# A change to a kernel

A Trainium2 kernel in raw Bass. Each change is traced through the code before it is run; then its result is given, and at the end why.

## The inputs

The reference program's inputs, by name, type and shape:

~~~text
dense_ctx: float32 [1024, 16]
ids: int32 [1024, 32]
tbl_0: float32 [1250, 64]
tbl_1: float32 [125000, 64]
tbl_2: float32 [1250, 64]
tbl_3: float32 [12500, 64]
tbl_4: float32 [12500, 64]
tbl_5: float32 [12500, 64]
tbl_6: float32 [1000, 64]
tbl_7: float32 [1250, 64]
tbl_8: float32 [125000, 64]
tbl_9: float32 [125000, 64]
tbl_10: float32 [1250, 64]
tbl_11: float32 [1000, 64]
tbl_12: float32 [1250, 64]
tbl_13: float32 [12500, 64]
tbl_14: float32 [1000, 64]
tbl_15: float32 [1250, 64]
tbl_16: float32 [1250, 64]
tbl_17: float32 [1000, 64]
tbl_18: float32 [12500, 64]
tbl_19: float32 [1000, 64]
tbl_20: float32 [1000, 64]
tbl_21: float32 [12500, 64]
tbl_22: float32 [1250, 64]
tbl_23: float32 [12500, 64]
tbl_24: float32 [1000, 64]
tbl_25: float32 [1250, 64]
tbl_26: float32 [1250, 64]
tbl_27: float32 [1000, 64]
tbl_28: float32 [1250, 64]
tbl_29: float32 [1250, 64]
tbl_30: float32 [1250, 64]
tbl_31: float32 [1250, 64]
W_top1: float32 [208, 512]
b_top1: float32 [512]
W_top2: float32 [512, 256]
b_top2: float32 [256]
W_top3: float32 [256, 1]
L0_rec_W0: float32 [128, 1024]
L0_rec_b0: float32 [128]
L0_rec_W1: float32 [128, 2048]
L0_rec_b1: float32 [128]
~~~

## The kernel

This version passes the check below.

~~~python
from contextlib import ExitStack
import concourse.bass as bass
from concourse import mybir
F32 = mybir.dt.float32
F32R = mybir.dt.float32r
I32 = mybir.dt.int32
ALU = mybir.AluOpType
ACT = mybir.ActivationFunctionType
AX = mybir.AxisListType
P = 128
B = 1024
F = 32
D = 64
O = 128
H = O // 2
DENSE = 16
H1, H2 = 512, 256
BC = B // P
DPC = 4
C = DPC * P
GPB = D // DPC
T = BC * GPB
SHIFTS = F // 2
SLOTS = [("L1", 0), ("L0", 0), ("L0", 1), ("L1", 1), ("L1", 2),
         ("L1", 3), ("L1", 4), ("L1", 5), ("L1", 6), ("L1", 7)]
NS = len(SLOTS)
LAG = 4
LOW_LAG = 2
NZ = 5
PLAIN = 12
LATE = 5
WHO_FIRST = "VNVNVNVNVN"
WHO = "VGGGVGGGVG"
SPREAD_FROM = PLAIN + 2
SPREAD_DMAS = 4
S_SQUARE = 1
S_STAGE = 3
S_STAGE_LOW = 2
S_TURN = 6
S_QUAD = 8
S_OUT1 = LAG - 1
S_L0_LAST = SLOTS.index(("L0", 1))
S_OUT0 = S_L0_LAST + LAG
def slots_of(t):
    if isinstance(t, int) and t < -1:
        return []
    if isinstance(t, int) and t < 0:
        return [s for s in range(NS) if SLOTS[s][0] == "L0"]
    if isinstance(t, int) and t == T - 1:
        return [s for s in range(NS) if SLOTS[s][0] == "L1"]
    return list(range(NS))
def who(t, s, first):
    return (WHO_FIRST if (t < PLAIN if isinstance(t, int) else first) else WHO)[s]
def spread(t, s, first):
    return s == 0 and (t >= SPREAD_FROM if isinstance(t, int) else not first)
def count(which, t, s, first):
    if isinstance(t, int):
        return sum(who(u, v, None) in which for u in range(-1, t + 1) for v in slots_of(u) if u < t or v <= s)
    t0 = 0 if first else PLAIN
    each = sum(w in which for w in (WHO_FIRST if first else WHO))
    return t * each + (count(which, t0, s, None) - t0 * each)
def cin_tower(nc, dense, ids, tables, w0, b0, w1, b1, wt1, bt1, wt2, bt2, wt3, x_rows, out):
    ctx = ExitStack()
    with ctx:
        def sb(name, shape, dt=F32):
            return ctx.enter_context(nc.sbuf_tensor(name, shape, dt))
        def ps(name, shape):
            return ctx.enter_context(nc.psum_tensor(name, shape, F32))
        def sem(name):
            return ctx.enter_context(nc.semaphore(name))
        emb = sb("emb", [P, BC * F, D])
        ids_sb = sb("ids_sb", [P, BC, F], I32)
        stage = sb("stage", [P, DPC, 2, 2, F], F32R)
        xhl0 = sb("xhl0", [P, C], F32R)
        xhl1 = sb("xhl1", [P, 2, C], F32R)
        x4 = sb("x4", [P, C])
        sq_r = sb("sq_r", [P, C], F32R)
        z = sb("z", [P, NZ, 2, C])
        z_hi = sb("z_hi", [P, NZ, 2, C], F32R)
        z_lo = sb("z_lo", [P, NZ, 2, C], F32R)
        hid2 = sb("hid2", [P, 2, C])
        direct = sb("direct", [P, C])
        rel1 = sb("rel1", [P, 2, C])
        acc0 = sb("acc0", [P, BC, C // 2])
        acc1 = sb("acc1", [P, BC, C // 2])
        ident = sb("ident", [P, P])
        ident_r = sb("ident_r", [P, P], F32R)
        sel_r = sb("sel_r", [P, F, H], F32R)
        rot_r = sb("rot_r", [P, SHIFTS, F], F32R)
        rep_r = sb("rep_r", [P, 4, F], F32R)
        w0_t = sb("w0_t", [P, SHIFTS // 4, O])
        w0_hi = sb("w0_hi", [P, SHIFTS // 4, O], F32R)
        w0_lo = sb("w0_lo", [P, SHIFTS // 4, O], F32R)
        w1_hi = sb("w1_hi", [P, F // 2, O], F32R)
        w1_lo = sb("w1_lo", [P, F // 2, O], F32R)
        w0_sq = sb("w0_sq", [P, O])
        w0_sq_r = sb("w0_sq_r", [P, O], F32R)
        w1_t = sb("w1_t", [P, F // 2, O])
        b0_sb = sb("b0_sb", [P, 1])
        b1_sb = sb("b1_sb", [P, 1])
        wt3_sb = sb("wt3_sb", [P, H2 // P])
        bt1_sb = sb("bt1_sb", [P, H1 // P])
        bt2_sb = sb("bt2_sb", [P, H2 // P])
        wt1a = sb("wt1a", [P, H1])
        scr = z[:, :, :, :].rearrange("p a b c -> p (a b c)")
        w0_sb, w0_sym = scr[:, 0:F * F], scr[:, F * F:2 * F * F]
        w0_pair = scr[:, 2 * F * F:2 * F * F + SHIFTS * F].rearrange("p (s i) -> p s i", i=F)
        w0_diag = scr[:, 3 * F * F:3 * F * F + P].rearrange("p (r i) -> p r i", i=F)
        fold = scr[:, 4 * F * F:4 * F * F + 2 * F]
        w1_sb = acc1[:, :, :].rearrange("p a b -> p (a b)")
        w1_mh = acc0[:, :, :].rearrange("p a b -> p (a b)")
        x_spread = w1_t[:, 0:2 * C // O, :].rearrange("p a b -> p (a b)").rearrange("p (a c) -> p a c", c=C)
        top = emb[:, :, :].rearrange("p a d -> p (a d)")
        feat_a, feat_b = top[:, 0:B], top[:, B:2 * B]
        h1_sb = top[:, 2 * B:2 * B + 4 * B].rearrange("p (k b) -> p k b", b=B)
        h2_sb = top[:, 6 * B:8 * B].rearrange("p (k b) -> p k b", b=B)
        y_sb = top[0:1, 8 * B:9 * B]
        odd_feat = top[:, 9 * B:10 * B]
        off = LATE * F * D
        wt1b = top[:, off:off + H1]
        off += H1
        wt2_sb = top[:, off:off + H1 // P * H2].rearrange("p (k n) -> p k n", n=H2)
        off += H1 // P * H2
        dense_sb = top[:, off:off + BC * DENSE].rearrange("p (c f) -> p c f", f=DENSE)
        pair = [ps(f"pair{i}", [P, 2, C]) for i in range(2)]
        p_out1 = ps("p_out1", [P, 2, C])
        p_out0 = ps("p_out0", [P, C])
        p_x = ps("p_x", [P, C])
        ids_loaded = sem("ids_loaded")
        w_loaded = sem("w_loaded")
        top_loaded = sem("top_loaded")
        gathered = [sem(f"gathered{i}") for i in range(BC)]
        emb_ready = sem("emb_ready")
        pool_made = sem("pool_made")
        ident_ready = sem("ident_ready")
        consts_ready = sem("consts_ready")
        w0_added = sem("w0_added")
        w0_folded = sem("w0_folded")
        w_turned = sem("w_turned")
        w_copied = sem("w_copied")
        acc_cleared = sem("acc_cleared")
        hi_staged = sem("hi_staged")
        w_split = sem("w_split")
        sq_ready = sem("sq_ready")
        zh_ready = sem("zh_ready")
        zl_vector = sem("zl_vector")
        zl_pool = sem("zl_pool")
        staged = sem("staged")
        transposed = sem("transposed")
        xhl0_ready = sem("xhl0_ready")
        xhl1_ready = sem("xhl1_ready")
        squared = sem("squared")
        quad_ready = sem("quad_ready")
        x4_ready = sem("x4_ready")
        x_rows_stored = sem("x_rows_stored")
        x_spread_loaded = sem("x_spread_loaded")
        selected = sem("selected")
        z_ready = sem("z_ready")
        contracted = sem("contracted")
        out0_ready = sem("out0_ready")
        hid_ready = sem("hid_ready")
        direct_ready = sem("direct_ready")
        direct_used = sem("direct_used")
        rel1_ready = sem("rel1_ready")
        rel1_used = sem("rel1_used")
        odd_summed = sem("odd_summed")
        dense_turned = sem("dense_turned")
        feat_cleared = sem("feat_cleared")
        feat_ready = sem("feat_ready")
        dense_ready = sem("dense_ready")
        top_mm = sem("top_mm")
        top_act = sem("top_act")
        stored = sem("stored")
        block = ctx.enter_context(nc.Block())
        def steps(eng, step):
            for t in (-2, -1, 0, 1):
                step(t)
            with eng.Fori(1, PLAIN // 2, 1) as i:
                step(2 * i, 0, True)
                step(2 * i + 1, 1, True)
            step(PLAIN)
            step(PLAIN + 1)
            with eng.Fori(PLAIN // 2 + 1, T // 2 - 1, 1) as i:
                step(2 * i, 0, False)
                step(2 * i + 1, 1, False)
            step(T - 2)
            step(T - 1)
        def has(t, k):
            return not isinstance(t, int) or 0 <= t + k < T
        BATCHES = [1, 4, 4, 4, 4, 4]
        TOP_ACTS = 2 * (H1 // P) + 2 * (H2 // P) + 2
        def turned(n):
            return pair[n % 2][:, 0, :]
        TOP_BANKS = [pair[0][:, 0, :], pair[0][:, 1, :], pair[1][:, 0, :], pair[1][:, 1, :]]
        def top_bank(n):
            return TOP_BANKS[n % 4]
        def pos(t, s):
            if isinstance(t, int):
                return count("NVG", t, s, None) - 1
            return t * NS + (pos(0, s))
        def at(t, p, s, n):
            return pos(t, s) % n if isinstance(t, int) else (p * NS + pos(0, s)) % n
        def lagged(t, p, first, n, lag):
            slots = slots_of(t)
            if n >= lag:
                return t, p, first, slots[n - lag]
            if isinstance(t, int) and t < 1:
                before = [(u, u % 2, None, s) for u in range(0, t) for s in slots_of(u)]
                k = len(before) - lag + n
                return before[k] if k >= 0 else None
            return t - 1, 1 - p, first, NS - lag + n
        def rest(t, lag):
            return [(t, t % 2, None, s) for s in slots_of(t)[-lag:]] if t in (-1, T - 1) else []
        W_LOADS = 4
        TOP_LOADS = 8
        def stage_low(eng, t):
            eng.wait_ge(hi_staged, t + 1)
            src = emb[:, bass.ds((t // GPB) * F, F), bass.ds((t % GPB) * DPC, DPC)].rearrange("p f d -> p d f")
            eng.tensor_tensor(stage[:, :, :, 1, :], src.unsqueeze(2).to_broadcast([P, DPC, 2, F]),
                              stage[:, :, :, 0, :], ALU.subtract).then_inc(staged, 1)
        @block.sync
        def _(sp):
            sp.dma_start(ids_sb[:, :, :], ids.rearrange("(c p) f -> p c f", p=P)).then_inc(ids_loaded, 16)
            sp.dma_start(w0_sb, w0).then_inc(w_loaded, 16)
            sp.dma_start(w1_sb, w1).then_inc(w_loaded, 16)
            sp.dma_start(b0_sb[:, :], b0.rearrange("(p a) -> p a", a=1)).then_inc(w_loaded, 16)
            sp.dma_start(b1_sb[:, :], b1.rearrange("(p a) -> p a", a=1)).then_inc(w_loaded, 16)
            sp.wait_ge(feat_cleared, 1)
            sp.dma_start(wt1a[0:DENSE, :], wt1[O + H:O + H + DENSE, :]).then_inc(top_loaded, 16)
            sp.dma_start(wt1a[H:P, :], wt1[0:H, :]).then_inc(top_loaded, 16)
            sp.dma_start(wt3_sb[:, :], wt3.rearrange("(k p) n -> p (k n)", p=P),
                         allow_slow_non_contiguous=True).then_inc(top_loaded, 16)
            sp.dma_start(bt1_sb[:, :], bt1.rearrange("(k p) -> p k", p=P),
                         allow_slow_non_contiguous=True).then_inc(top_loaded, 16)
            sp.dma_start(bt2_sb[:, :], bt2.rearrange("(k p) -> p k", p=P),
                         allow_slow_non_contiguous=True).then_inc(top_loaded, 16)
            def load_spread(t):
                n = t - SPREAD_FROM
                sp.wait_ge(x4_ready, t + 1)
                if not isinstance(t, int):
                    sp.wait_ge(x_spread_loaded, 16 * SPREAD_DMAS * n)
                sp.dma_start(x_rows, x4[0:4, :]).then_inc(x_rows_stored, 16)
                sp.wait_ge(x_rows_stored, 16 * (n + 1))
                if isinstance(t, int):
                    sp.wait_ge(contracted, pos(PLAIN - 1, NS - 1) + 1)
                else:
                    sp.wait_ge(z_ready, pos(t - 1, 0) + 1)
                for m in range(SPREAD_DMAS):
                    sp.dma_start(x_spread[(m % 2) * H:(m % 2 + 1) * H, m // 2, :],
                                 x_rows[m, :].partition_broadcast(H)).then_inc(x_spread_loaded, 16)
            load_spread(SPREAD_FROM)
            with sp.Fori(SPREAD_FROM + 1, T, 1) as t:
                load_spread(t)
            sp.wait_ge(staged, (LATE + 1) * GPB)
            sp.dma_start(wt1b[:, :], wt1[H:H + O, :]).then_inc(top_loaded, 16)
            sp.dma_start(wt2_sb[:, :, :], wt2.rearrange("(k p) n -> p k n", p=P)).then_inc(top_loaded, 16)
            sp.dma_start(dense_sb[:, :, :], dense.rearrange("(c p) f -> p c f", p=P)).then_inc(top_loaded, 16)
            sp.wait_ge(top_act, TOP_ACTS)
            sp.dma_start(out.rearrange("b a -> a b"), y_sb).then_inc(stored, 16)
            sp.wait_ge(stored, 16)
        @block.gpsimd
        def _(pool):
            def gather(c, fields):
                for f in fields:
                    pool.indirect_dma_start(
                        emb[:, c * F + f, :], None, tables[f],
                        bass.IndirectOffsetOnAxis(ap=ids_sb[:, c, f:f + 1], axis=0),
                    ).then_inc(gathered[c], 16)
            EARLY = 3
            made = [0]
            def after(ins):
                made[0] += 1
                ins.then_inc(pool_made, 1)
                pool.wait_ge(pool_made, made[0])
            after(pool.memset(ident[:, :], 0.0))
            pool.affine_select(out=ident[:, :], in_=ident[:, :], compare_op=ALU.not_equal, fill=1.0, base=0,
                               pattern=[[-1, P]], channel_multiplier=1).then_inc(ident_ready, 1)
            after(pool.memset(fold[:, :], 0.0))
            for base in range(F, -P, -F):
                after(pool.affine_select(out=fold[:, :], in_=fold[:, :], compare_op=ALU.not_equal, fill=1.0,
                                         base=base, pattern=[[-1, 2 * F]], channel_multiplier=1))
            pool.tensor_copy(fold[:, 0:1], fold[:, 0:1]).then_inc(ident_ready, 1)
            pool.wait_ge(ids_loaded, 16)
            gather(0, range(F))
            for c in range(BC):
                if c + 1 < BC:
                    gather(c + 1, range(EARLY))
                pool.wait_ge(gathered[c], 16 * F)
                pool.sem_inc(emb_ready, 1)
                if c + 1 < BC:
                    gather(c + 1, range(EARLY, F))
            def low_part(t, p, first, s):
                if who(t, s, first) != "G":
                    return
                pool.wait_ge(zh_ready, count("VG", t, s, first))
                buf = at(t, p, s, NZ)
                pool.tensor_tensor(z_lo[:, buf, :, :], z[:, buf, :, :], z_hi[:, buf, :, :],
                                   ALU.subtract).then_inc(zl_pool, 1)
            def step(t, p=None, first=None):
                p = t % 2 if p is None else p
                for s in range(NS):
                    if s in slots_of(t):
                        low_part(t, p, first, s)
                    if s == S_STAGE_LOW and has(t, 2):
                        stage_low(pool, t + 2)
            step(PLAIN)
            step(PLAIN + 1)
            with pool.Fori(PLAIN // 2 + 1, T // 2 - 1, 1) as i:
                step(2 * i, 0, False)
                step(2 * i + 1, 1, False)
            pool.wait_ge(staged, GPB)
            pool.memset(feat_a[:, :], 0.0).then_inc(feat_cleared, 1)
            step(T - 2)
            step(T - 1)
        @block.scalar
        def _(act):
            act.wait_ge(w_loaded, 16 * W_LOADS)
            for n in range(len(BATCHES)):
                act.wait_ge(w_turned, n + 1)
                width = BATCHES[n] * O
                if n == 0:
                    full, high = w0_sq[:, :], w0_sq_r[:, :]
                elif n == 1:
                    full, high = (w[:, :, :].rearrange("p a b -> p (a b)") for w in (w0_t, w0_hi))
                else:
                    full, high = (w[:, 4 * (n - 2):4 * (n - 1), :].rearrange("p a b -> p (a b)")
                                  for w in (w1_t, w1_hi))
                nc.scalar.copy(full, turned(n)[:, 0:width]).then_inc(w_copied, 1)
                nc.scalar.copy(high, turned(n)[:, 0:width]).then_inc(w_copied, 1)
            def stage_high(t):
                act.wait_ge(emb_ready, t // GPB + 1)
                if not isinstance(t, int) or t > 0:
                    act.wait_ge(transposed, t)
                src = emb[:, bass.ds((t // GPB) * F, F), bass.ds((t % GPB) * DPC, DPC)].rearrange("p f d -> p d f")
                nc.scalar.copy(stage[:, :, :, 0, :],
                               src.unsqueeze(2).to_broadcast([P, DPC, 2, F])).then_inc(hi_staged, 1)
            def copy_xhl0(t):
                act.wait_ge(transposed, t + 1)
                if not isinstance(t, int) or t > 0:
                    act.wait_ge(selected, pos(t - 2, S_L0_LAST) + 1)
                nc.scalar.copy(xhl0[:, :], p_x[:, :]).then_inc(xhl0_ready, 1)
            def copy_xhl1(t, p):
                act.wait_ge(xhl0_ready, t + 1)
                if not isinstance(t, int) or t > 1:
                    act.wait_ge(selected, pos(t - 2, NS - 1) + 1)
                nc.scalar.copy(xhl1[:, p, :], xhl0[:, :]).then_inc(xhl1_ready, 1)
            def copy_x4(t, first):
                act.wait_ge(quad_ready, t + 1)
                if not isinstance(t, int) or t > 0:
                    act.wait_ge(z_ready, pos(t - 2, S_L0_LAST) + 1)
                if spread(t - 1, 0, first):
                    act.wait_ge(x_rows_stored, 16 * (t - SPREAD_FROM))
                nc.scalar.copy(x4[:, :], p_x[:, :]).then_inc(x4_ready, 1)
                act.wait_ge(x4_ready, t + 1)
                nc.scalar.activation(p_x[:, :], p_x[:, :], ACT.Square).then_inc(squared, 1)
            def square_high(t):
                act.wait_ge(squared, 2 * t + 1)
                if not isinstance(t, int) or t > 0:
                    act.wait_ge(out0_ready, t)
                nc.scalar.copy(sq_r[:, :], p_x[:, :]).then_inc(squared, 1)
            def relu_out0(t, p):
                act.wait_ge(out0_ready, t + 1)
                if not isinstance(t, int) or t > 1:
                    act.wait_ge(z_ready, pos(t - 2, NS - 1) + 1)
                nc.scalar.activation(hid2[0:H, p, :], p_out0[0:H, :], ACT.Relu,
                                     bias=b0_sb[0:H, :]).then_inc(hid_ready, 1)
                nc.scalar.activation(hid2[H:P, p, :], p_out0[0:H, :], ACT.Relu,
                                     bias=b0_sb[0:H, :]).then_inc(hid_ready, 1)
            def relu_direct(t, p):
                if not isinstance(t, int) or t > 1:
                    act.wait_ge(direct_used, t - p)
                rows = slice(0, H) if p else slice(H, P)
                nc.scalar.activation(direct[rows, :], p_out0[H:P, :], ACT.Relu,
                                     bias=b0_sb[H:P, :]).then_inc(direct_ready, 1)
            def relu_out1(t, p):
                act.wait_ge(contracted, pos(t, NS - 1) + 1)
                if not isinstance(t, int) or t > 1:
                    act.wait_ge(rel1_used, 2 * (t - 1))
                nc.scalar.activation(rel1[:, p, :], p_out1[:, p, :], ACT.Relu,
                                     bias=b1_sb[:, :]).then_inc(rel1_ready, 1)
            def high_part(t, p, first, s):
                if who(t, s, first) == "N":
                    return
                act.wait_ge(z_ready, pos(t, s) + 1)
                if not isinstance(t, int) or pos(t, s) >= NZ:
                    act.wait_ge(contracted, pos(t, s) + 1 - NZ)
                buf = at(t, p, s, NZ)
                nc.scalar.copy(z_hi[:, buf, :, :], z[:, buf, :, :]).then_inc(zh_ready, 1)
            def step(t, p=None, first=None):
                p = t % 2 if p is None else p
                for s in range(NS):
                    if s in slots_of(t):
                        high_part(t, p, first, s)
                    if s == 0 and has(t, 0):
                        relu_direct(t, p)
                    if s == S_SQUARE and has(t, 1):
                        square_high(t + 1)
                    if s == 2 and has(t, 1):
                        copy_xhl1(t + 1, 1 - p)
                    if s == S_STAGE and has(t, 2):
                        stage_high(t + 2)
                    if s == S_OUT1 and has(t, -1):
                        relu_out1(t - 1, 1 - p)
                    if s == S_TURN and has(t, 2):
                        copy_xhl0(t + 2)
                    if s == S_OUT0 + 1 and has(t, 1):
                        relu_out0(t + 1, 1 - p)
                    if s == S_QUAD + 1 and has(t, 2):
                        copy_x4(t + 2, first)
            steps(act, step)
            relu_out1(T - 1, (T - 1) % 2)
            done = 0
            act.wait_ge(top_loaded, 16 * TOP_LOADS)
            act.wait_ge(feat_cleared, 2)
            for half in range(2):
                act.wait_ge(dense_turned, half + 1)
                nc.scalar.copy(feat_a[0:DENSE, half * C:(half + 1) * C],
                               p_out0[0:DENSE, :] if half == 0 else p_x[0:DENSE, :]).then_inc(dense_ready, 1)
            for half in range(2):
                cols = slice(half * C, (half + 1) * C)
                for k in range(H1 // P):
                    done += 1
                    act.wait_ge(top_mm, done)
                    nc.scalar.activation(h1_sb[:, k, cols], top_bank(done - 1), ACT.Relu,
                                         bias=bt1_sb[:, k:k + 1]).then_inc(top_act, 1)
            for half in range(2):
                cols = slice(half * C, (half + 1) * C)
                for k in range(H2 // P):
                    done += 1
                    act.wait_ge(top_mm, done)
                    nc.scalar.activation(h2_sb[:, k, cols], top_bank(done - 1), ACT.Relu,
                                         bias=bt2_sb[:, k:k + 1]).then_inc(top_act, 1)
            for half in range(2):
                done += 1
                act.wait_ge(top_mm, done)
                nc.scalar.copy(y_sb[:, half * C:(half + 1) * C],
                               top_bank(done - 1)[0:1, :]).then_inc(top_act, 1)
        EARLIER, LAST = slice(0, BC - 1), slice(BC - 1, BC)
        @block.vector
        def _(dve):
            nc.vector.memset(wt1a[:, :], 0.0).then_inc(feat_cleared, 1)
            dve.wait_ge(ident_ready, 2)
            nc.vector.tensor_copy(ident_r[:, :], ident[:, :])
            nc.vector.tensor_copy(sel_r[:, :, :], fold[:, 0:F].unsqueeze(2).to_broadcast([P, F, H]))
            for s in range(SHIFTS):
                nc.vector.tensor_copy(rot_r[:, s, :], fold[:, s + 1:s + 1 + F])
            nc.vector.tensor_copy(rep_r[:, :, :],
                                  fold[:, 0:F].unsqueeze(1).to_broadcast([P, 4, F])).then_inc(consts_ready, 1)
            dve.wait_ge(w_loaded, 16 * W_LOADS)
            v = w0_sb.rearrange("p (i j) -> p i j", j=F)
            nc.vector.tensor_tensor(w0_sym.rearrange("p (i j) -> p i j", j=F), v,
                                    w0_sb.rearrange("p (i j) -> p j i", j=F), ALU.add).then_inc(w0_added, 1)
            nc.vector.tensor_copy(w1_mh.rearrange("p (m h) -> p m h", h=H),
                                  w1_sb.rearrange("p (h m) -> p m h", m=F))
            for r in range(4):
                nc.vector.tensor_scalar(w0_diag[:, r, :], w0_sb[:, 0:F * F:F + 1], 1.0, None, ALU.mult)
            dve.wait_ge(w0_added, 1)
            for s in range(1, SHIFTS + 1):
                scale = 0.5 if s == SHIFTS else 1.0
                split = F - s
                nc.vector.tensor_scalar(w0_pair[:, s - 1, 0:split], w0_sym[:, s:s + (F + 1) * (split - 1) + 1:F + 1],
                                        scale, None, ALU.mult)
                start = (F + 1) * split + s - F
                last = nc.vector.tensor_scalar(w0_pair[:, s - 1, split:F],
                                               w0_sym[:, start:start + (F + 1) * (s - 1) + 1:F + 1],
                                               scale, None, ALU.mult)
            last.then_inc(w0_folded, 1)
            for n in range(len(BATCHES)):
                dve.wait_ge(w_copied, 2 * (n + 1))
                if n == 0:
                    for q in (1, 3):
                        rows = slice(q * F, (q + 1) * F)
                        last = nc.vector.tensor_tensor(w0_sq_r[rows, :], w0_sq[rows, :], w0_sq_r[rows, :],
                                                       ALU.subtract)
                elif n == 1:
                    last = nc.vector.tensor_tensor(w0_lo[:, :, :], w0_t[:, :, :], w0_hi[:, :, :], ALU.subtract)
                else:
                    k = slice(4 * (n - 2), 4 * (n - 1))
                    last = nc.vector.tensor_tensor(w1_lo[:, k, :], w1_t[:, k, :], w1_hi[:, k, :], ALU.subtract)
                last.then_inc(w_split, 1)
            def squares_low(t):
                dve.wait_ge(squared, 2 * (t + 1))
                nc.vector.tensor_tensor(sq_r[H:P, :], p_x[H:P, :], sq_r[H:P, :], ALU.subtract).then_inc(sq_ready, 1)
            def multiply(t, p, first, s, other):
                g = pos(t, s)
                if spread(t, s, first):
                    rows = x_spread
                    dve.wait_ge(x_spread_loaded, 16 * SPREAD_DMAS * (t - SPREAD_FROM + 1))
                else:
                    rows = pair[at(t, p, s, 2)]
                    dve.wait_ge(selected, g + 1)
                if not isinstance(t, int) or g >= NZ:
                    dve.wait_ge(contracted, g + 1 - NZ)
                nc.vector.tensor_tensor(z[:, at(t, p, s, NZ), :, :], rows[:, :, :],
                                        other.unsqueeze(1).to_broadcast([P, 2, C]),
                                        ALU.mult).then_inc(z_ready, 1)
            def low_part(entry, a):
                if entry is None or who(entry[0], entry[3], entry[2]) != "V":
                    return
                t, p, first, s = entry
                dve.wait_ge(zh_ready, count("VG", t, s, first))
                buf = at(t, p, s, NZ)
                nc.vector.tensor_tensor(z_lo[:, buf, a, :], z[:, buf, a, :], z_hi[:, buf, a, :],
                                        ALU.subtract).then_inc(zl_vector, 1)
            def add_up(t, before, acc, src, used):
                for half in range(2):
                    if half or not isinstance(t, int) or before > 0:
                        dve.wait_ge(used, before + half)
                    dst = acc[:, bass.ds(t // GPB, 1), :]
                    nc.vector.tensor_tensor(dst, dst, src[:, half * (C // 2):(half + 1) * (C // 2)].unsqueeze(1),
                                            ALU.add).then_inc(used, 1)
            def add_direct(t):
                dve.wait_ge(direct_ready, t + 1)
                add_up(t, t - 1, acc0, direct, direct_used)
            def add_rel1(t, p):
                dve.wait_ge(rel1_ready, t + 1)
                add_up(t, 2 * t, acc1, rel1[:, p, :], rel1_used)
            def dim_sums(dst, acc, groups):
                return nc.vector.tensor_reduce(dst[:, groups.start * P:groups.stop * P].rearrange("p (c b) -> p c b", b=P),
                                               acc[:, groups, :].rearrange("p c (d b) -> p c b d", b=P),
                                               AX.X, ALU.add)
            def even_sums(groups, chunks):
                dve.wait_ge(feat_cleared, 2)
                dve.wait_ge(direct_used, chunks)
                dim_sums(feat_a[H:P, :], acc0[H:P, :, :], groups)
            def odd_sums(groups):
                dim_sums(odd_feat[H:P, :], acc0[0:H, :, :], groups).then_inc(odd_summed, 1)
            def both_sums(groups, n):
                dve.wait_ge(odd_summed, n)
                cols = slice(groups.start * P, groups.stop * P)
                nc.vector.tensor_tensor(feat_a[H:P, cols], feat_a[H:P, cols], odd_feat[H:P, cols],
                                        ALU.add).then_inc(feat_ready, 1)
            def rel1_sums(groups, chunks):
                dve.wait_ge(rel1_used, 2 * chunks)
                dim_sums(feat_b, acc1, groups).then_inc(feat_ready, 1)
            dve.wait_ge(w_turned, len(BATCHES))
            nc.vector.memset(acc0[:, :, :], 0.0).then_inc(acc_cleared, 1)
            nc.vector.memset(acc1[:, :, :], 0.0).then_inc(acc_cleared, 1)
            dve.wait_ge(acc_cleared, 2)
            def step(t, p=None, first=None):
                p = t % 2 if p is None else p
                slots = slots_of(t)
                for s in range(NS):
                    if s in slots:
                        kind, k = SLOTS[s]
                        if (kind, k) == ("L1", 0):
                            dve.wait_ge(hid_ready, 2 * (t + 1))
                        if (kind, k) == ("L0", 0):
                            dve.wait_ge(x4_ready, t + 2)
                        multiply(t, p, first, s, x4[:, :] if kind == "L0" else hid2[:, p, :])
                        for a in (1, 0):
                            low_part(lagged(t, p, first, slots.index(s), LOW_LAG + a), a)
                    if s == S_SQUARE + 3 and has(t, 1):
                        squares_low(t + 1)
                    if s == S_STAGE + 2 and has(t, 2) and (t < PLAIN if isinstance(t, int) else first):
                        stage_low(dve, t + 2)
                    if isinstance(t, int) and (t, s) == (T - 2, 1):
                        even_sums(EARLIER, T - GPB)
                    if isinstance(t, int) and (t, s) == (T - 2, 5):
                        odd_sums(EARLIER)
                    if isinstance(t, int) and (t, s) == (T - 2, 9):
                        both_sums(EARLIER, 1)
                    if isinstance(t, int) and (t, s) == (T - 1, 5):
                        rel1_sums(EARLIER, T - GPB)
                    if s == 8 and p == 1 and has(t, 0):
                        add_direct(t)
                    if s == 7 and has(t, -1):
                        add_rel1(t - 1, 1 - p)
                if isinstance(t, int):
                    left = rest(t, LOW_LAG + 1)
                    for i, entry in enumerate(left):
                        for a in range(2):
                            if a == 1 or len(left) <= LOW_LAG or i > 0:
                                low_part(entry, a)
            steps(dve, step)
            even_sums(LAST, T)
            odd_sums(LAST)
            both_sums(LAST, 2)
            add_rel1(T - 1, (T - 1) % 2)
            rel1_sums(LAST, T)
        @block.tensor
        def _(pe):
            pe.wait_ge(ident_ready, 1)
            pe.wait_ge(w0_folded, 1)
            for n, batch in enumerate(BATCHES):
                if n >= 2:
                    pe.wait_ge(w_copied, 2 * (n - 1))
                for a in range(batch):
                    if n == 0:
                        src = w0_diag.rearrange("p r i -> p (r i)")
                    elif n == 1:
                        src = w0_pair[:, 4 * a:4 * a + 4, :].rearrange("p s i -> p (s i)")
                    else:
                        j = 4 * (n - 2) + a
                        src = w1_mh[:, j * P:(j + 1) * P]
                    last = nc.tensor.transpose(turned(n)[:, a * O:(a + 1) * O], src, ident[:, :])
                last.then_inc(w_turned, 1)
            pe.wait_ge(w_copied, 2 * len(BATCHES))
            pe.wait_ge(w_split, len(BATCHES))
            pe.wait_ge(consts_ready, 1)
            def transpose_chunk(t):
                pe.wait_ge(staged, t + 1)
                if not isinstance(t, int) or t > 0:
                    pe.wait_ge(sq_ready, t)
                for d in range(DPC):
                    last = nc.tensor.matmul(p_x[:, d * P:(d + 1) * P], stage[:, d, :, :, :].rearrange("p c l f -> p (c l f)"), ident_r[:, :],
                                            start=True, stop=True)
                last.then_inc(transposed, 1)
            def quadruple(t):
                pe.wait_ge(xhl0_ready, t + 1)
                nc.tensor.matmul(p_x[:, :], rep_r[0:2 * F, :, :].rearrange("p r i -> p (r i)"), xhl0[0:2 * F, :],
                                 start=True, stop=True).then_inc(quad_ready, 1)
            def select(t, p, first, s):
                kind, k = SLOTS[s]
                g = pos(t, s)
                x = xhl1[:, p, :] if kind == "L1" else xhl0[:, :]
                if spread(t, s, first):
                    return
                if (kind, k) == ("L1", 1 if spread(t, 0, first) else 0):
                    pe.wait_ge(xhl1_ready, t + 1)
                if not isinstance(t, int) or g >= 2:
                    pe.wait_ge(z_ready, g - 1)
                for a in range(2):
                    rows = slice(a * 2 * F, (a + 1) * 2 * F)
                    j = 2 * k + a
                    pick = (sel_r[rows, 2 * j:2 * j + 2, :] if kind == "L1" else rot_r[rows, 4 * j:4 * j + 4, :]
                            ).rearrange("p a b -> p (a b)")
                    last = nc.tensor.matmul(pair[at(t, p, s, 2)][:, a, :], pick, x[rows, :],
                                            start=True, stop=True)
                after_spread = slots_of(t).index(s) == 1 and spread(t, 0, first)
                last.then_inc(selected, 2 if after_spread else 1)
            def squares(t):
                pe.wait_ge(sq_ready, t + 1)
                nc.tensor.matmul(p_out0[:, :], w0_sq_r[:, :], sq_r[:, :], start=False,
                                 stop=True).then_inc(out0_ready, 1)
            def contract(entry):
                if entry is None:
                    return
                t, p, first, s = entry
                kind, k = SLOTS[s]
                if (kind, k) == ("L0", 0) and (not isinstance(t, int) or t >= 0):
                    pe.wait_ge(direct_ready, t + 1)
                if (kind, k) == ("L1", 0) and (not isinstance(t, int) or t > 1):
                    pe.wait_ge(rel1_ready, t - 1)
                maker = who(t, s, first)
                if maker == "N":
                    pe.wait_ge(z_ready, pos(t, s) + 1)
                else:
                    pe.wait_ge(zh_ready, count("VG", t, s, first))
                buf = at(t, p, s, NZ)
                full, high, low = (w1_t, w1_hi, w1_lo) if kind == "L1" else (w0_t, w0_hi, w0_lo)
                dst = p_out1[:, p, :] if kind == "L1" else p_out0[:, :]
                tiles = F // 2 if kind == "L1" else SHIFTS // 4
                work = []
                for a in range(2):
                    j = 2 * k + a
                    if maker == "N":
                        work.append((full[:, j, :], z[:, buf, a, :], a, False))
                    else:
                        work += [(w[:, j, :], z_hi[:, buf, a, :], a, False) for w in (high, low)]
                if maker != "N":
                    work += [(high[:, 2 * k + a, :], z_lo[:, buf, a, :], a, True) for a in range(2)]
                for i, (w, x, a, x_low) in enumerate(work):
                    if maker == "V" and x_low:
                        pe.wait_ge(zl_vector, 2 * count("V", t, s, first) - 1 + a)
                    if maker == "G" and x_low and a == 0:
                        pe.wait_ge(zl_pool, count("G", t, s, first))
                    last = nc.tensor.matmul(dst, w, x, start=(k == 0 and i == 0),
                                            stop=(kind == "L1" and 2 * k + 2 == tiles and i == len(work) - 1))
                last.then_inc(contracted, 1)
                if (kind, k) == ("L0", 1):
                    squares(t + 1)
            def step(t, p=None, first=None):
                p = t % 2 if p is None else p
                slots = slots_of(t)
                for s in range(NS):
                    if s in slots:
                        select(t, p, first, s)
                        contract(lagged(t, p, first, slots.index(s), LAG))
                    if s == S_TURN and has(t, 2):
                        transpose_chunk(t + 2)
                    if s == S_QUAD and has(t, 2):
                        quadruple(t + 2)
                for entry in rest(t, LAG) if isinstance(t, int) else []:
                    contract(entry)
            steps(pe, step)
            pe.wait_ge(top_loaded, 16 * TOP_LOADS)
            pe.wait_ge(direct_ready, T)
            pe.wait_ge(sq_ready, T)
            for c in range(BC):
                bank = p_out0 if c < 4 else p_x
                last = nc.tensor.transpose(bank[0:DENSE, (c % 4) * P:(c % 4 + 1) * P], dense_sb[:, c, :], ident[:, :])
                if c % 4 == 3:
                    last.then_inc(dense_turned, 1)
            done = 0
            for half in range(2):
                pe.wait_ge(feat_ready, 2 + 2 * half)
                pe.wait_ge(dense_ready, half + 1)
                cols = slice(half * C, (half + 1) * C)
                for k in range(H1 // P):
                    if done >= 4:
                        pe.wait_ge(top_act, done - 3)
                    nc.tensor.matmul(top_bank(done), wt1a[:, k * P:(k + 1) * P], feat_a[:, cols], start=True, stop=False)
                    nc.tensor.matmul(top_bank(done), wt1b[:, k * P:(k + 1) * P], feat_b[:, cols], start=False,
                                     stop=True).then_inc(top_mm, 1)
                    done += 1
            for half in range(2):
                cols = slice(half * C, (half + 1) * C)
                for k in range(H2 // P):
                    pe.wait_ge(top_act, max(done - 3, 4 * (half + 1)))
                    for q in range(H1 // P):
                        last = nc.tensor.matmul(top_bank(done), wt2_sb[:, q, k * P:(k + 1) * P], h1_sb[:, q, cols],
                                                start=(q == 0), stop=(q == H1 // P - 1))
                    last.then_inc(top_mm, 1)
                    done += 1
            for half in range(2):
                cols = slice(half * C, (half + 1) * C)
                pe.wait_ge(top_act, max(done - 3, 8 + 2 * (half + 1)))
                for q in range(H2 // P):
                    last = nc.tensor.matmul(top_bank(done)[0:1, :], wt3_sb[:, q:q + 1], h2_sb[:, q, cols],
                                            start=(q == 0), stop=(q == H2 // P - 1))
                last.then_inc(top_mm, 1)
                done += 1
_FIRST = ["dense_ctx", "ids"]
_TABLES = [f"tbl_{i}" for i in range(F)]
_REST = ["L0_rec_W0", "L0_rec_b0", "L0_rec_W1", "L0_rec_b1", "W_top1", "b_top1", "W_top2", "b_top2", "W_top3"]
def kernel(**inputs):
    import numpy as np
    import concourse.bacc as bacc
    from concourse.bass_utils import run_bass_kernel_spmd
    nc = bacc.Bacc("TRN2", target_bir_lowering=False, num_devices=1)
    arrays, aps = {}, {}
    for name in _FIRST + _TABLES + _REST:
        a = np.ascontiguousarray(inputs[name])
        arrays[f"in_{name}"] = a
        aps[name] = nc.dram_tensor(f"in_{name}", a.shape, mybir.dt.from_np(a.dtype), kind="ExternalInput").ap()
    x_rows = nc.dram_tensor("x_rows", (4, C), F32, kind="Internal").ap()
    out = nc.dram_tensor("out_y", (B, 1), F32, kind="ExternalOutput").ap()
    cin_tower(nc, aps["dense_ctx"], aps["ids"], [aps[n] for n in _TABLES], *[aps[n] for n in _REST], x_rows, out)
    return run_bass_kernel_spmd(nc, [arrays], core_ids=[0]).results[0]["out_y"]
~~~

## The check

Each version is built for the chip and then run in the instruction-level simulator with its race detector on. The run must end, and the outputs must be finite and agree with the reference within bounds. A version can fail by a data race, a semaphore race, a deadlock, NaN or inf, wrong values, a read of memory that it has not written, or a refusal by the build. The simulator fills memory that was never written with NaN and refuses most reads of bytes that still belong to an earlier tile.

## Change 1, to the kernel above

~~~diff
--- before.py
+++ after.py
@@ -31,8 +31,10 @@
 LATE = 5
 WHO_FIRST = "VNVNVNVNVN"
 WHO = "VGGGVGGGVG"
+SPREAD = (SLOTS.index(("L1", 0)), SLOTS.index(("L1", 1)))
 SPREAD_FROM = PLAIN + 2
 SPREAD_DMAS = 4
+ROWS_SPREAD = len(SPREAD) * SPREAD_DMAS
 S_SQUARE = 1
 S_STAGE = 3
 S_STAGE_LOW = 2
@@ -52,7 +54,7 @@
 def who(t, s, first):
     return (WHO_FIRST if (t < PLAIN if isinstance(t, int) else first) else WHO)[s]
 def spread(t, s, first):
-    return s == 0 and (t >= SPREAD_FROM if isinstance(t, int) else not first)
+    return s in SPREAD and (t >= SPREAD_FROM if isinstance(t, int) else not first)
 def count(which, t, s, first):
     if isinstance(t, int):
         return sum(who(u, v, None) in which for u in range(-1, t + 1) for v in slots_of(u) if u < t or v <= s)
@@ -109,7 +111,8 @@
         fold = scr[:, 4 * F * F:4 * F * F + 2 * F]
         w1_sb = acc1[:, :, :].rearrange("p a b -> p (a b)")
         w1_mh = acc0[:, :, :].rearrange("p a b -> p (a b)")
-        x_spread = w1_t[:, 0:2 * C // O, :].rearrange("p a b -> p (a b)").rearrange("p (a c) -> p a c", c=C)
+        x_spread = w1_t[:, 0:2 * len(SPREAD) * C // O, :].rearrange("p a b -> p (a b)").rearrange(
+            "p (n a c) -> p n a c", c=C, a=2)
         top = emb[:, :, :].rearrange("p a d -> p (a d)")
         feat_a, feat_b = top[:, 0:B], top[:, B:2 * B]
         h1_sb = top[:, 2 * B:2 * B + 4 * B].rearrange("p (k b) -> p k b", b=B)
@@ -153,7 +156,7 @@
         quad_ready = sem("quad_ready")
         x4_ready = sem("x4_ready")
         x_rows_stored = sem("x_rows_stored")
-        x_spread_loaded = sem("x_spread_loaded")
+        x_spread_loaded = [sem(f"x_spread_loaded{i}") for i in range(len(SPREAD))]
         selected = sem("selected")
         z_ready = sem("z_ready")
         contracted = sem("contracted")
@@ -238,16 +241,18 @@
                 n = t - SPREAD_FROM
                 sp.wait_ge(x4_ready, t + 1)
                 if not isinstance(t, int):
-                    sp.wait_ge(x_spread_loaded, 16 * SPREAD_DMAS * n)
-                sp.dma_start(x_rows, x4[0:4, :]).then_inc(x_rows_stored, 16)
+                    sp.wait_ge(x_spread_loaded[-1], 16 * SPREAD_DMAS * n)
+                sp.dma_start(x_rows, x4[0:ROWS_SPREAD, :]).then_inc(x_rows_stored, 16)
                 sp.wait_ge(x_rows_stored, 16 * (n + 1))
                 if isinstance(t, int):
                     sp.wait_ge(contracted, pos(PLAIN - 1, NS - 1) + 1)
-                else:
-                    sp.wait_ge(z_ready, pos(t - 1, 0) + 1)
-                for m in range(SPREAD_DMAS):
-                    sp.dma_start(x_spread[(m % 2) * H:(m % 2 + 1) * H, m // 2, :],
-                                 x_rows[m, :].partition_broadcast(H)).then_inc(x_spread_loaded, 16)
+                for i, s in enumerate(SPREAD):
+                    if not isinstance(t, int):
+                        sp.wait_ge(z_ready, pos(t - 1, s) + 1)
+                    for m in range(SPREAD_DMAS):
+                        sp.dma_start(x_spread[(m % 2) * H:(m % 2 + 1) * H, i, m // 2, :],
+                                     x_rows[i * SPREAD_DMAS + m, :].partition_broadcast(H)
+                                     ).then_inc(x_spread_loaded[i], 16)
             load_spread(SPREAD_FROM)
             with sp.Fori(SPREAD_FROM + 1, T, 1) as t:
                 load_spread(t)
@@ -484,8 +489,8 @@
             def multiply(t, p, first, s, other):
                 g = pos(t, s)
                 if spread(t, s, first):
-                    rows = x_spread
-                    dve.wait_ge(x_spread_loaded, 16 * SPREAD_DMAS * (t - SPREAD_FROM + 1))
+                    rows = x_spread[:, SPREAD.index(s), :, :]
+                    dve.wait_ge(x_spread_loaded[SPREAD.index(s)], 16 * SPREAD_DMAS * (t - SPREAD_FROM + 1))
                 else:
                     rows = pair[at(t, p, s, 2)]
                     dve.wait_ge(selected, g + 1)
@@ -616,7 +621,7 @@
                 x = xhl1[:, p, :] if kind == "L1" else xhl0[:, :]
                 if spread(t, s, first):
                     return
-                if (kind, k) == ("L1", 1 if spread(t, 0, first) else 0):
+                if (kind, k) == ("L1", len(SPREAD) if spread(t, 0, first) else 0):
                     pe.wait_ge(xhl1_ready, t + 1)
                 if not isinstance(t, int) or g >= 2:
                     pe.wait_ge(z_ready, g - 1)
@@ -627,7 +632,8 @@
                             ).rearrange("p a b -> p (a b)")
                     last = nc.tensor.matmul(pair[at(t, p, s, 2)][:, a, :], pick, x[rows, :],
                                             start=True, stop=True)
-                after_spread = slots_of(t).index(s) == 1 and spread(t, 0, first)
+                before = slots_of(t).index(s) - 1
+                after_spread = before >= 0 and spread(t, slots_of(t)[before], first)
                 last.then_inc(selected, 2 if after_spread else 1)
             def squares(t):
                 pe.wait_ge(sq_ready, t + 1)
@@ -734,7 +740,7 @@
         a = np.ascontiguousarray(inputs[name])
         arrays[f"in_{name}"] = a
         aps[name] = nc.dram_tensor(f"in_{name}", a.shape, mybir.dt.from_np(a.dtype), kind="ExternalInput").ap()
-    x_rows = nc.dram_tensor("x_rows", (4, C), F32, kind="Internal").ap()
+    x_rows = nc.dram_tensor("x_rows", (ROWS_SPREAD, C), F32, kind="Internal").ap()
     out = nc.dram_tensor("out_y", (B, 1), F32, kind="ExternalOutput").ap()
     cin_tower(nc, aps["dense_ctx"], aps["ids"], [aps[n] for n in _TABLES], *[aps[n] for n in _REST], x_rows, out)
     return run_bass_kernel_spmd(nc, [arrays], core_ids=[0]).results[0]["out_y"]
~~~

### Trace

1. The hunks, in order.
- Constants: `SPREAD` = slots of ("L1",0) and ("L1",1), that is (0, 3); `ROWS_SPREAD` = 2·4 = 8.
- `spread` returns true for s in (0, 3) instead of s == 0.
- `x_spread` becomes a four-index view `p n a c` over `w1_t[:, 0:16, :]`.
- `x_spread_loaded` becomes a list of two semaphores.
- `load_spread` stores 8 rows of `x4` to `x_rows`, waits only on `x_spread_loaded[-1]`, and loads two groups of four broadcasts with a `z_ready` wait before each.
- `multiply` picks group and semaphore by `SPREAD.index(s)`.
- `select` moves the `xhl1_ready` wait to ("L1", 2) and rewrites `after_spread`, which sets the increment of `selected`.
- DRAM `x_rows` grows to (8, 512).

2. Does the wider view fit? 2·2·512/128 = 16, and `w1_t` is `[P, F // 2, O]` = [128, 16, 128]. The view covers exactly the tensor, 2048 floats per partition, and regroups to n=2, a=2, c=512. No new SBUF is used.

3. Is the second half of `w1_t` still a weight at that moment? `contract` reads `full` only for maker "N", which occurs only in `WHO_FIRST`, t < 12. The first load waits `contracted` ≥ `pos(PLAIN - 1, NS - 1) + 1`, so every such matmul has ended. The `w1_lo` subtraction that reads `w1_t` precedes `w_split`, which the tensor engine awaits before the main loop. The overlay is safe.

4. Are the broadcast rows the right fields? `rep_r` repeats the 32 fields four times, so `x4` rows 0–7 are fields 0–7. For k=1 `select` takes `sel_r[rows, 2 * j:2 * j + 2, :]` with j = 2 and 3: fields 4,5 then 6,7, one per partition half. The load uses row `i * SPREAD_DMAS + m`, half m%2, plane m//2: for i=1 rows 4,5 into plane 0 and 6,7 into plane 1. Values match. The three-dimensional slice in `multiply` matches `rows[:, :, :]`, and both inputs start at partition 0.

5. Can a load overwrite rows that the multiply still reads? Group 0 at t waits `z_ready` ≥ pos(t-1, 0)+1 and group 1 waits pos(t-1, 3)+1, the positions of their last readers. The vector engine issues these z products in slot order, each bumping `z_ready`. At t=14 no earlier reader exists. Closed.

6. Is the store of `x_rows` at t ordered after group 0's reads of t-1? The wait is now `x_spread_loaded[-1]` ≥ 64n, which counts group 1 only; group 0's semaphore is not waited here. `copy_x4(t)` is in step t-2, so `x4_ready` brings no proof from slot 0 of t-1. What remains is queue behaviour. Each broadcast has 64 as its outer count on both sides, so by the Trainium skill's DMA page k = 16, and each engine's semaphore increment is a strongly ordered write landing after that engine's earlier writes. Group 1's full count from all 16 engines then implies that group 0's earlier writes, hence its reads, are over. On hardware that orders it; a detector that counts only explicit waits for DMA might object. This remains a possible, not a certain, fault.

7. Does `x4` get rewritten too early? `copy_x4` awaits `x_rows_stored` 16·(t − 14) when `spread(t - 1, 0, first)` holds, so the store of t-1 has ended. Eight rows instead of four fall under the same count. Closed.

8. The pair banks: select at s=4 waits `z_ready` ≥ g−1, meaning position g−2 (slot 2), the bank's previous reader by parity. Slot 3 leaves its bank untouched. The `xhl1_ready` wait for spread steps moved to ("L1", 2), slot 4, now the first user of `xhl1`. Closed.

9. The count of `selected`, ordinary steps. The vector engine waits `selected` ≥ g+1 with g counting every slot, so skipped selects must be made up. In a full step such as t=20, slot 0 returns; slot 1 has before = 0, spread, +2; slot 2 +1; slot 3 returns; slot 4 has before = 3, spread, +2; slots 5–9 give +5. Sum 10, as needed. The other readers, `copy_xhl0` at pos(t-2, 2)+1 and `copy_xhl1` at pos(t-2, 9)+1, also match.

10. The last step, t = T−1 = 127. `slots_of` returns only L1 slots: [0, 3, 4, 5, 6, 7, 8, 9]. Here slots 0 and 3 are adjacent. Slot 0 returns, slot 3 returns, and neither increments. Slot 4 has before = index 1, which is slot 3, spread, so `last.then_inc(selected, 2 if after_spread else 1)` gives 2. Three positions (slots 0, 3, 4) are covered by an increment of 2. Slots 5–9 add 5.

11. Totals. t=−1 gives 2, t=0..126 gives 1270, so `selected` enters the last step at 1272, equal to pos(127, 0). The step adds 7: final 1279. The last product, slot 9, has g = 2 + 1270 + 8 − 1 = 1279 and waits `selected` ≥ 1280.

12. Does it stop earlier, or does some later increment save it? Slot 4 waits 1275; after select 4 the value is 1274, but select 5 needs only `z_ready` ≥ g−1, which slot 3's product supplies, so it lifts the value to 1275. The products then trail by one select through slot 8, which waits 1279 and gets it from select 9. No select follows slot 9, so 1280 never comes. The tensor engine then stands in `contract` for that slot on `zh_ready`, ACT in `high_part` on `z_ready`, and sync on `top_act`.

13. Weighing: the shortfall of one in `selected` at t=127 is met on every schedule, and the run cannot end. The `x_rows` reuse of step 6 comes earlier but is ordered by the strongly ordered increments, so it ranks lower. Forecast: the vector engine hangs at the last slot of the last step.

Verdict before the run: it deadlocks (chance of passing: 3 in 100).

### Result

The version deadlocked.

~~~text
DeadlockException: Deadlock detected!
simulate(): machine quiescent with 22 timeline(s) still parked — deadlock:
  The program has branches, so an instruction said to be still to come may never run.
  Core 0: DVE is stuck at I-2801 (EventSemaphore, just before kernel.py:499): selected (Sem136) is 1279 and must be >= 1280. Everything found on this core that adds to it has run; PE I-4254 (Matmult, kernel.py:633) is the last
~~~

## Trying a fix

Steps 10 to 12 found this fault. The DVE wait at I-2801 asks `selected` (Sem136) for 1280, the last product's `g + 1`. PE's final increment, I-4254, leaves 1279, because `after_spread` credits only one of the two adjacent skipped slots, 0 and 3.

~~~diff
--- before.py
+++ after.py
@@ -633,7 +633,9 @@
                     last = nc.tensor.matmul(pair[at(t, p, s, 2)][:, a, :], pick, x[rows, :],
                                             start=True, stop=True)
-                before = slots_of(t).index(s) - 1
-                after_spread = before >= 0 and spread(t, slots_of(t)[before], first)
-                last.then_inc(selected, 2 if after_spread else 1)
+                before = slots_of(t)[:slots_of(t).index(s)]
+                covered = 1
+                while before and spread(t, before.pop(), first):
+                    covered += 1
+                last.then_inc(selected, covered)
             def squares(t):
                 pe.wait_ge(sq_ready, t + 1)
~~~

The increment now covers the whole run of skipped slots: 3 at slot 4 of step 127, so `selected` ends at 1280. Full steps still add 2, 1, 2 and five ones; steps before 14 add ones. Slot 4's product needs 1275 and gets it only after its select. New is an increment of 3 on a matmul, where 2 already ran. The final head and output store, hidden so far, are unchanged; the `x_rows` reuse is ordered by ring order and full counts. Chance of passing: 92 in 100.

The patched version passed the check.

The pass confirms that the run now ends and its outputs agree; the patched version was not run on a chip. The patch cures the fault: `covered` makes the increments match the skipped positions, adds no wait, and gives up nothing of the change. The pass also shows that an increment of 3 is accepted here. It does not test the `x_rows` reuse on hardware. The printed code shows no other place that makes up this count.

## Why change 1 failed

The deciding rule comes from the code: the increments of `selected` must equal the positions that `pos` counts, however many neighbouring slots `select` skips. The starting kernel kept it because only slot 0 was spread, so slot 3, at index 1 of the last step, added the missing one. The unmet wait would hold on a chip too; the Trainium skill's page on debugging hangs names unsatisfiable semaphore waits as a cause.

The trace in hindsight. The forecast was right, and steps 10 and 11 decided it.

Step 12 has one false detail: "The tensor engine then stands in `contract` for that slot on `zh_ready`". Slot 8 is made by "V", and its low parts come only after slot 9's product on the stuck vector engine. By the code, the tensor engine stops earlier, in `contract` for slot 8, on `zl_vector`.

The doubt in step 6, reuse of `x_rows` after waiting on `x_spread_loaded[-1]` alone, brought no objection in either run; the patched version keeps those lines. Within one ring a later packet's write comes after an earlier packet's read, and group 1's full count covers all 16 engines, so group 0's reads are over.

To carry over. When more slots skip a shared counting semaphore and one neighbour makes up the count, recount the increments for every shape of step, the shortened last one included, where skipped slots can become adjacent.
